# A change to a kernel

A Trainium2 kernel in Tile for eight cores. Each change is traced through the code before it is run; then its result is given, and at the end why.

## The inputs

From the reference program:

~~~python
kernel_name = 'mk_perceiver_d1_seqx_r2_522e7c'
~~~

The reference program's inputs, by name, type and shape, before any split over the cores:

~~~text
x: bfloat16 [1, 256, 512]
ctx_1024: bfloat16 [1, 25088, 512]
L0_xattn_Wq: bfloat16 [512, 512]
L0_xattn_Wk: bfloat16 [512, 512]
L0_xattn_Wv: bfloat16 [512, 512]
L0_xattn_gq: bfloat16 [32]
L0_xattn_bq: bfloat16 [32]
L0_xattn_gk: bfloat16 [32]
L0_xattn_bk: bfloat16 [32]
L0_xattn_Wp: bfloat16 [512, 512]
L0_xattn_bp: bfloat16 [512]
L0_attn_qkv_w: bfloat16 [512, 1536]
L0_attn_qkv_b: bfloat16 [1536]
L0_attn_out_w: bfloat16 [512, 512]
L0_attn_out_b: bfloat16 [512]
L0_ffn_ln_g: bfloat16 [512]
L0_ffn_ln_b: bfloat16 [512]
L0_ffn_router_w: bfloat16 [512, 8]
L0_ffn_up_W: bfloat16 [8, 512, 2048]
L0_ffn_up_b: bfloat16 [8, 2048]
L0_ffn_down_W: bfloat16 [8, 2048, 512]
L0_ffn_down_b: bfloat16 [8, 512]
L0_ffn_spec0_W: bfloat16 [2, 2048, 2048]
L0_ffn_spec0_b: bfloat16 [2, 2048]
L0_ffn_ln0_g: bfloat16 [2, 2048]
L0_ffn_ln0_b: bfloat16 [2, 2048]
L0_ffn_spec1a_W: bfloat16 [2, 2048, 1024]
L0_ffn_spec1a_b: bfloat16 [2, 1024]
L0_ffn_spec1b_W: bfloat16 [2, 1024, 2048]
L0_ffn_spec1b_b: bfloat16 [2, 2048]
L0_ffn_ln1_g: bfloat16 [2, 2048]
L0_ffn_ln1_b: bfloat16 [2, 2048]
L0_ffn_spec2_W: bfloat16 [2, 2048, 2048]
L0_ffn_spec2_b: bfloat16 [2, 2048]
~~~

## The kernel

This version passes the check below. Parts that the changes do not touch are left out, as marked.

~~~python
from contextlib import ExitStack
import ml_dtypes
import numpy as np
import concourse.bass as bass
from concourse import mybir
BF = mybir.dt.bfloat16
F32 = mybir.dt.float32
I32 = mybir.dt.int32
ACT = mybir.ActivationFunctionType
OP = mybir.AluOpType
ALL = ("core_a", "core_b", "hbm")
GRP = [list(range(8))]
AX = mybir.AxisListType.X
def input_shard_spec():
    p = "L0_ffn_"
    s = {"ctx_1024": (None, ALL, None)}
    s[p + "up_W"] = (None, None, ALL)
    s[p + "up_b"] = (None, ALL)
    s[p + "down_W"] = (None, ALL, None)
    for n in ("spec0_W", "spec1a_W", "spec1b_W", "spec2_W"):
        s[p + n] = (None, None, ALL)
    for n in ("spec0_b", "ln0_g", "ln0_b", "spec1a_b", "spec1b_b", "ln1_g", "ln1_b", "spec2_b"):
        s[p + n] = (None, ALL)
    return s
def kernel(tc, ins, outs):
    nc = tc.nc
    V, S, P, G, D = nc.vector, nc.scalar, nc.tensor, nc.gpsimd, nc.sync
    pid = nc.sync.partition_id()
    f = lambda n: ins["L0_ffn_" + n]
    xa = lambda n: ins["L0_xattn_" + n]
    la = lambda n: ins["L0_attn_" + n]
    x, ctx, out = ins["x"], ins["ctx_1024"], outs[0]
    cen = np.zeros((128, 128), np.float32)
    for g in range(4):
# ... lines 35 to 46 left out
    with es:
        W = es.enter_context(tc.sbuf_pool(name="persist", bufs=1))
        def T(shape, dt=BF, name=None):
            return W.tile(shape, dt, name=name)
        def rsqrt(pool, xin, yout, shape, iters, tag, flat=False):
            y = pool.tile(shape, F32, name=tag + "_y", tag=tag + "_y")
            t = pool.tile(shape, F32, name=tag + "_t", tag=tag + "_t")
            fl = (lambda a: a.rearrange("p a b -> p (a b)")) if flat else (lambda a: a)
            xin, yout, y, t = fl(xin), fl(yout), fl(y[:]), fl(t[:])
            V.tensor_scalar(y.bitcast(I32), xin.bitcast(I32), -0.5, float(0x5F3759DF), OP.mult, OP.add)
            for i in range(iters):
                V.scalar_tensor_tensor(t, y, -0.5, y, OP.mult, OP.mult)
                V.tensor_mul(t, t, xin)
                V.scalar_tensor_tensor(yout if i == iters - 1 else y, t, 1.5, y, OP.add, OP.mult)
        wkT, wvT = T([128, 4, 512], name="wkT"), T([128, 4, 512], name="wvT")
        wpT = T([128, 4, 512], name="wpT")
        qT = T([128, 4, 256], name="qT")
        q3 = T([128, 4, 256], name="q3")
        ones = T([128, 128], name="ones")
# ... lines 66 to 80 left out
        idf = T([128, 128], F32, name="idf")
        osb = T([128, 8, 4, 32], name="osb")
        mw = {n: T([128, 8 if n in ("up", "down") else 2, k, w], name=n) for n, k, w in
              (("up", 4, 256), ("spec1a", 16, 128), ("spec0", 16, 256), ("spec1b", 8, 256), ("spec2", 16, 256), ("down", 2, 512))}
        R = {}
# ... lines 86 to 88 left out
        A = st1.enter_context(tc.sbuf_pool(name="s1", bufs=1))
        ps0 = ExitStack()
        P0 = ps0.enter_context(tc.psum_pool(name="ps0", bufs=1))
        xn_ = A.tile([128, 2, 512], BF, name="xnat")
        wk_n = A.tile([128, 4, 512], BF, name="wk_n")
        wq_n = A.tile([128, 4, 512], BF, name="wq_n", tag="wq_n", bufs=1)
        gr = A.tile([4, 4, 32], BF, name="gr")
        rows = A.tile([80, 128], BF, name="rows")
        cT = [A.tile([128, 4, 512], BF, name="cT%d" % c, tag="cT", bufs=3) for c in range(6)]
        cTs = A.tile([128, 4, 128], BF, name="cTs")
        V.memset(ones[:], 1.0)
        S.activation(dum[:], ones[0:1, 0:1], ACT.Sigmoid)
        S.dma_start(out=cstt[:], in_=cst_d[:])
        S.dma_start(out=xn_[:], in_=x[0].rearrange("(t p) c -> p t c", p=128))
        D.dma_start(out=wq_n[:], in_=xa("Wq").rearrange("(o p) c -> p o c", p=128))
        D.dma_start(out=wk_n[:], in_=xa("Wk").rearrange("(o p) c -> p o c", p=128))
        def load_chunk(c):
            D.dma_start_transpose(out=cT[c][:], in_=ctx[0, 512 * c:512 * c + 512])
        load_chunk(0)
        D.dma_start_transpose(out=wvT[:], in_=xa("Wv")[:])
        load_chunk(1)
        for i, n in enumerate(("gq", "bq", "gk", "bk")):
            S.dma_start(out=gr[i:i + 1], in_=xa(n).rearrange("(a b d) -> a b d", a=1, b=1).to_broadcast([1, 4, 32]))
        V.memset(onesf[:], 1.0 / 512)
        G.memset(q3[:], 0.0)
        G.memset(cTs[:], 0.0)
        def mt(dt=F32, name="mt"):
            return P0.tile([128, 512] if dt == F32 else [128, 4, 128], dt, name=name, tag="mt", bufs=8)
        wqT = A.tile([128, 4, 512], BF, name="wqT")
        def prep_w(nat, dst):
            for c in range(4):
                ps = mt()
                for o in range(4):
                    P.matmul(ps[:, o * 128:o * 128 + 128], lhsT=nat[:, o, c * 128:c * 128 + 128], rhs=cent, start=True, stop=True)
                (V.tensor_copy if c % 2 else S.copy)(dst[:, c], ps[:])
        xst = A.tile([128, 2, 6], F32, name="xst")
        xmv = A.tile([128, 2, 2], F32, name="xmv")
        xln = A.tile([128, 2, 512], BF, name="xln")
        xlT = A.tile([128, 4, 256], BF, name="xlT")
# ... lines 128 to 131 left out
        for t in range(2):
            V.tensor_scalar(xln[:, t], xn_[:, t], xmv[:, t, 0:1], None, OP.subtract)
        prep_w(wq_n, wqT)
        for t in range(2):
            ps = mt(BF)
            for c in range(4):
                P.transpose(ps[:, c], xln[:, t, c * 128:c * 128 + 128], ident)
            V.tensor_copy(xlT[:, :, t * 128:t * 128 + 128], ps[:])
        ss4 = A.tile([128, 4, 16], F32, name="ss4")
        sq4 = A.tile([128, 4, 512], BF, name="sq4")
        r4 = A.tile([128, 4, 16], F32, name="r4")
        n4 = A.tile([128, 4, 512], BF, name="n4", tag="wq_n", bufs=1)
        p4 = []
        for t in range(2):
            ps = mt()
            for c in range(4):
                P.matmul(ps[:], lhsT=xlT[:, c, t * 128:t * 128 + 128], rhs=wqT[:, c], start=c == 0, stop=c == 3)
            S.activation(sq4[:, t], ps[:], ACT.Square)
            p4.append(ps)
        prep_w(wk_n, wkT)
        def cTile(t):
            return cTs[:] if t == 24 else cT[t // 4][:, :, (t % 4) * 128:(t % 4) * 128 + 128]
        for t in range(2):
            ps = mt()
            for c in range(4):
                P.matmul(ps[:], lhsT=cTile(t)[:, c], rhs=wkT[:, c], start=c == 0, stop=c == 3)
            S.activation(sq4[:, 2 + t], ps[:], ACT.Square)
            p4.append(ps)
        h32 = lambda a: a.rearrange("p (h d) -> p h d", d=32)
        xve = A.tile([128, 2], F32, name="xve")
        V.tensor_scalar(xve[:], xmv[:, :, 1], 1e-5, 1e-5, OP.add, OP.mult)
        for h in range(2):
            V.tensor_reduce(out=ss4[:, 2 * h:2 * h + 2], in_=sq4[:, 2 * h:2 * h + 2].rearrange("p t (h d) -> p t h d", d=32), axis=AX, op=OP.add)
        for t in range(2):
            V.tensor_scalar(ss4[:, t], ss4[:, t], 1 / 32, xve[:, t:t + 1], OP.mult, OP.add)
        V.tensor_scalar(ss4[:, 2:], ss4[:, 2:], 1 / 32, 1e-5, OP.mult, OP.add)
        rsqrt(A, ss4[:], r4[:], [128, 4, 16], 2, "r4", flat=True)
        for t in range(4):
            V.tensor_tensor(out=h32(n4[:, t]), in0=h32(p4[t][:]), in1=r4[:, t].unsqueeze(2).to_broadcast([128, 16, 32]), op=OP.mult)
        gps = mt(BF, "gps")
        P.transpose(gps[:, 0, :4], gr[:].rearrange("a b d -> a (b d)"), ident[:4, :4])
        V.tensor_copy(gcol[:], gps[:, 0, :4])
        V.tensor_scalar(gqs[:], gcol[:, 0:2], 32 ** -0.5, None, OP.mult)
        gk, bk = gcol[:, 2:3], gcol[:, 3:4]
        kh_t, v_t, kc_t = {}, {}, {}
        def khtile(t):
            kh_t[t] = A.tile([128, 4, 128], BF, name="kh%d" % t, tag="kh", bufs=5)
            return kh_t[t]
        for t in range(4):
            ps = mt(BF)
            for j in range(4):
                P.transpose(ps[:, j], n4[:, t, j * 128:j * 128 + 128], ident)
            if t < 2:
                V.tensor_scalar(qT[:, :, t * 128:t * 128 + 128], ps[:], gqs[:, 0:1], gqs[:, 1:2], OP.mult, OP.add)
                S.copy(q3[96:128, :, t * 128:t * 128 + 128], qT[96:128, :, t * 128:t * 128 + 128])
            else:
                V.tensor_scalar(khtile(t - 2)[:], ps[:], gk, bk, OP.mult, OP.add)
        ps0.close()
        PS = st1.enter_context(tc.psum_pool(name="ps1", bufs=1, reuse_waits="tile"))
        SR = PS.tile([128, 5, 512], F32, name="SR")
        OT = PS.tile([128, 4, 256], F32, name="OT")
        def kv(t, w, name):
            ps = PS.tile([128, 512], F32, name="kvp", tag="kvp", bufs=1)
            for c in range(4):
                P.matmul(ps[:], lhsT=cTile(t)[:, c], rhs=w[:, c], start=c == 0, stop=c == 3)
            o = A.tile([128, 512], BF, name=name, tag=name, bufs=4 if name == "vv" else 6)
            V.tensor_copy(o[:], ps[:])
            return o
        def k_step(t):
            kc_t[t] = kv(t, wkT, "kc")
            sq = A.tile([128, 512], BF, name="sq%d" % t, tag="sq", bufs=3)
            G.tensor_mul(sq[:], kc_t[t][:], kc_t[t][:])
            return sq
        def v_step(t):
            v_t[t] = kv(t, wvT, "vv")
        def k_red(sq, ss, i):
            V.tensor_reduce(out=ss[:, i], in_=h32(sq[:]), axis=AX, op=OP.add)
        def newton_ops(ss, rs, n):
            y = A.tile([128, n, 16], F32, name="ny", tag="ny", bufs=2)
            u = A.tile([128, n, 16], F32, name="nu", tag="nu", bufs=2)
            fl = lambda a: a.rearrange("p a b -> p (a b)")
            x_, y_, u_ = fl(ss[:]), fl(y[:]), fl(u[:])
            ops = [lambda: V.tensor_scalar(x_, x_, 1 / 32, 1e-5, OP.mult, OP.add),
                   lambda: V.tensor_scalar(y_.bitcast(I32), x_.bitcast(I32), -0.5, float(0x5F3759DF), OP.mult, OP.add)]
            for i in range(2):
                ops += [lambda: V.scalar_tensor_tensor(u_, y_, -0.5, y_, OP.mult, OP.mult),
                        lambda: V.tensor_mul(u_, u_, x_),
                        lambda i=i: V.scalar_tensor_tensor(fl(rs[:]) if i else y_, u_, 1.5, y_, OP.add, OP.mult)]
            return ops
        def k_norm(t, rs, i):
            kn = A.tile([128, 512], BF, name="kn%d" % t, tag="kn", bufs=3)
            G.tensor_tensor(out=h32(kn[:]), in0=h32(kc_t[t][:]), in1=rs[:, i].unsqueeze(2).to_broadcast([128, 16, 32]), op=OP.mult)
            kr = A.tile([128, 4, 128], BF, name="kr%d" % t, tag="kr", bufs=4)
            D.dma_start_transpose(out=kr[:], in_=kn[:])
            return kr
        def k_fin(t, kr):
            V.tensor_scalar(khtile(t)[:], kr[:], gk, bk, OP.mult, OP.add)
        pos = [0]
        ats = {}
        def s_row(h):
            t, jp = divmod(h, 2)
            pos[0] = (4 * h) % 5
            for jj in range(2):
                for g in range(3):
                    b, j = (pos[0] + g) % 5, 2 * jp + jj
                    P.matmul(SR[:, b, jj * 256:jj * 256 + 256], lhsT=kh_t[t][32 * g:32 * g + 32, j], rhs=qT[32 * g:32 * g + 32, j],
                             start=True, stop=True, tile_position=(32 * g, 0))
        def s_full(h):
            t, jp = divmod(h, 2)
            b = (pos[0] + 3) % 5
            for jj in range(2):
                P.matmul(SR[:, b, jj * 256:jj * 256 + 256], lhsT=kh_t[t][:, 2 * jp + jj], rhs=q3[:, 2 * jp + jj], start=True, stop=True)
        def sig(h):
            at = ats[h] = A.tile([128, 4, 512], BF, name="at%d" % h, tag="at", bufs=4)
            g = 0
            while g < 4:
                b = (pos[0] + g) % 5
                n = 2 if (g == 0 and b + 1 < 5) or (g == 1 and pos[0] == 4) else 1
                S.activation(at[:, g:g + n], SR[:, b:b + n], ACT.Sigmoid)
                g += n
        def av(h):
            t, jp = divmod(h, 2)
            for jj in range(2):
                for g in range(4):
                    j = 2 * jp + jj
                    P.matmul(OT[32 * g:32 * g + 32, j], lhsT=v_t[t][:, (4 * j + g) * 32:(4 * j + g) * 32 + 32],
                             rhs=ats[h][:, g, jj * 256:jj * 256 + 256], start=t == 0 and jj == 0, stop=t == 24,
                             tile_position=(0, 32 * g), skip_group_check=True)
        def load_rest():
            n = 0
            yield lambda: D.dma_start(out=xown[:], in_=x[0, bass.ds(pid * 32, 32), :])
            for key, ap in (("bp", xa("bp").rearrange("(a p) -> a p", p=128)),
                            ("qkb", la("qkv_b")[0:1024].rearrange("(a p) -> a p", p=128)),
                            ("ob", la("out_b").rearrange("(a p) -> a p", p=128)),
                            ("lng", f("ln_g").rearrange("(a p) -> a p", p=128)),
                            ("lnb", f("ln_b").rearrange("(a p) -> a p", p=128)),
                            *[(k, f(k).rearrange("e (i p) -> (e i) p", p=128)) for k in
                              ("up_b", "spec0_b", "ln0_g", "ln0_b", "spec1a_b", "spec1b_b", "ln1_g", "ln1_b", "spec2_b")]):
                m = ap.shape[0]
                yield lambda n=n, m=m, ap=ap: D.dma_start(out=rows[n:n + m], in_=ap)
                R[key] = n
                n += m
            R["n"] = n
            yield lambda: D.dma_start(out=vb[:], in_=la("qkv_b")[1024:1536].rearrange("(a c) -> a c", a=1))
            yield lambda: D.dma_start(out=mask[:], in_=msk_d[bass.ds(pid, 1)].rearrange("a p h q -> (a p) h q"))
            yield lambda: D.dma_start(out=idf[:], in_=idf_d[:])
            yield lambda: D.dma_start(out=rw[:], in_=f("router_w").rearrange("(c p) e -> p c e", p=128))
            yield lambda: D.dma_start(out=dnb[:], in_=f("down_b")[:])
            yield lambda: D.dma_start_transpose(out=wpT[:], in_=xa("Wp")[:])
            for h in range(2):
                yield lambda h=h: D.dma_start(out=qkvw[:, 2 * h:2 * h + 2], in_=la("qkv_w")[256 * h:256 * h + 256].rearrange("(c p) n -> p c n", p=128))
            yield lambda: D.dma_start(out=outw[:], in_=la("out_w").rearrange("(c p) n -> p c n", p=128))
            for e in range(0, 8, 2):
                yield lambda e=e: D.dma_start(out=mw["up"][:, e], in_=f("up_W")[e].rearrange("(c p) n -> p c n", p=128))
                yield lambda e=e: D.dma_start(out=mw["up"][:, e + 1], in_=f("up_W")[e + 1].rearrange("(c p) n -> p c n", p=128))
            for n, h in (("spec1a", 1), ("spec0", 2), ("spec1b", 1), ("spec2", 2)):
                k = mw[n].shape[2] // h
                for e in range(2):
                    for i in range(h):
                        yield lambda n=n, e=e, i=i, k=k: D.dma_start(out=mw[n][:, e, i * k:i * k + k], in_=f(n + "_W")[e, i * k * 128:(i + 1) * k * 128].rearrange("(k p) n -> p k n", p=128))
            for e in range(8):
                yield lambda e=e: D.dma_start(out=mw["down"][:, e], in_=f("down_W")[e].rearrange("(i p) n -> p i n", p=128))
        loads = list(load_rest())
        li = [0]
        def next_load(n=1):
            for _ in range(n):
                if li[0] < len(loads):
                    loads[li[0]]()
                    li[0] += 1
        LA = 6
        v_step(0)
        v_step(1)
        D.dma_start_transpose(out=cTs[:, :, :64], in_=ctx[0, 3072:3136])
        pend = {}
        sqs = {}
        def pair_tiles(a):
            return [t for t in (a, a + 1) if t < 25]
        for a in (2, 4):
            for t in pair_tiles(a):
                sqs[t] = k_step(t)
            ss = A.tile([128, 2, 16], F32, name="ss%d" % a, tag="ss", bufs=2)
            for i, t in enumerate(pair_tiles(a)):
                k_red(sqs[t], ss, i)
            rs = A.tile([128, 2, 16], BF, name="rs%d" % a, tag="rs", bufs=2)
            for o in newton_ops(ss, rs, 2):
                o()
            for i, t in enumerate(pair_tiles(a)):
                k_fin_kr = k_norm(t, rs, i)
                pend[t] = k_fin_kr
        nops, ss_cur, prevp = [], None, None
        fin_q = [2, 3, 4, 5]
        for h in range(50):
            t, jp = divmod(h, 2)
            if h % 4 == 0:
                if prevp is not None:
                    rs_new = A.tile([128, 2, 16], BF, name="rsl%d" % h, tag="rs", bufs=2)
                    nops = newton_ops(prevp[1], rs_new, 2)
                    npair = (prevp[0], rs_new)
                else:
                    npair = None
                a = t + LA
                ss_cur = A.tile([128, 2, 16], F32, name="ssl%d" % h, tag="ss", bufs=2) if a < 25 else None
                if ss_cur is not None and a == 24:
                    V.memset(ss_cur[:], 32.0)
            s_row(h)
            if h >= 2:
                av(h - 2)
            s_full(h)
            sig(h)
            if h % 4 in (0, 1):
                for o in nops[4 * (h % 4):4 * (h % 4) + 2]:
                    o()
            if jp == 0 and t + LA < 25:
                sqs[t + LA] = k_step(t + LA)
            if jp == 1 and t + 2 < 25:
                v_step(t + 2)
            if h % 4 in (0, 1):
                for o in nops[4 * (h % 4) + 2:4 * (h % 4) + 4]:
                    o()
            if jp == 1 and t + LA < 25:
                k_red(sqs[t + LA], ss_cur, t % 2)
            if h % 4 in (2, 3) and npair is not None:
                tt = npair[0] + h % 4 - 2
                if tt < 25:
                    pend[tt] = k_norm(tt, npair[1], h % 4 - 2)
                    fin_q.append(tt)
            if fin_q and (h < 4 or h % 4 in (0, 1)):
                if fin_q[0] in pend and fin_q[0] <= t + 5:
                    tt = fin_q.pop(0)
                    k_fin(tt, pend[tt])
            if h % 4 == 3:
                prevp = (t - 1 + LA, ss_cur) if ss_cur is not None else None
                nops = []
                npair = None
            if h % 8 == 1 and h // 8 + 2 < 6:
                load_chunk(h // 8 + 2)
            next_load(2 if h < 16 else 1 if h < 48 else 99)
            if h == 24:
                n = R["n"]
                ps = PS.tile([128, 4, 128], BF, name="rowps", tag="kvp", bufs=1)
                P.transpose(ps[:, 0, :n], rows[:n], ident[:n, :n])
                V.tensor_copy(cols[:, :n], ps[:, 0, :n])
            if h == 26:
                ps = PS.tile([128, 4, 128], BF, name="xops", tag="kvp", bufs=1)
                for c in range(4):
                    P.transpose(ps[:, c, :32], xown[:, c * 128:c * 128 + 128], ident[:32, :32])
                V.tensor_tensor(out=xTp[:], in0=ps[:, :, :32], in1=cols[:, R["bp"]:R["bp"] + 4].unsqueeze(2).to_broadcast([128, 4, 32]), op=OP.add)
        av(48)
        av(49)
        def col(k, i=0, m=1):
            return cols[:, R[k] + i:R[k] + i + m]
        V.tensor_copy(osb[:, :, 0:2].rearrange("p s j q -> p j s q"), OT[:, 0:2].rearrange("p j (s q) -> p j s q", s=8))
        S.copy(osb[:, :, 2:4].rearrange("p s j q -> p j s q"), OT[:, 2:4].rearrange("p j (s q) -> p j s q", s=8))
        S.activation(dum[:], osb[0:1, 0, 3, 0:1], ACT.Exp)
        st1.close()
        def bcast(pairs, kind):
            with tc.collective(replica_groups=GRP, shared_outs=[d for d, _, _ in pairs], sems=1) as cc:
                (r,) = cc.sems
                tot = 0
                for d, s, pat in pairs:
                    kw = dict(sizes=pat[1]) if pat[1] else {}
                    kw[kind] = pat[0]
                    tot += cc.remote_dma_broadcast_einops(d, s, remote_sem=r, **kw)
                cc.wait_inc(r, tot, acquire=[d for d, _, _ in pairs])
        AG = ("R p f -> S p R f", None)
        A2A = ("R p S f -> S p R f", None)
        PT_ = ExitStack()
        B = PT_.enter_context(tc.sbuf_pool(name="s2", bufs=1))
        PT = PT_.enter_context(tc.psum_pool(name="ps2", bufs=1))
        oall = B.tile([128, 8, 128], BF, name="oall")
        bcast([(oall[:], osb[:].rearrange("p s j q -> p s (j q)"), A2A)], "rearrange")
        def pt(name, tag="pt", shape=(128, 4, 32), dt=F32, bufs=2):
            return PT.tile(list(shape), dt, name=name, tag=tag, bufs=bufs)
        def reduce8(src, name):
            ps = pt(name)
            for r in range(8):
                P.matmul(ps[:].rearrange("p j q -> p (j q)"), lhsT=ident, rhs=src[:, r], start=r == 0, stop=r == 7)
            return ps
        ps = reduce8(oall, "osum")
        oT = B.tile([128, 4, 32], BF, name="oT")
        V.tensor_copy(oT[:], ps[:])
        def proj(w, n, src, name, off=0):
            ps = pt(name, tag="pj", shape=(128, n, 32), bufs=1)
            for o in range(n):
                for c in range(4):
                    P.matmul(ps[:, o], lhsT=w[:, c, off + o * 128:off + o * 128 + 128], rhs=src[:, c],
                             start=o == 0 and c == 0, stop=c == 3, skip_group_check=True)
            return ps
        ps = proj(wpT, 4, oT, "wp")
        x1 = B.tile([128, 4, 32], F32, name="x1")
        V.tensor_tensor(out=x1[:], in0=ps[:], in1=xTp[:], op=OP.add)
        def lnT(src, name):
# ... lines 424 to 426 left out
            d = B.tile([128, 4, 32], F32, name=name + "d")
            V.tensor_tensor(out=d[:], in0=src[:], in1=ps[:].unsqueeze(1).to_broadcast([128, 4, 32]), op=OP.subtract)
            q = B.tile([128, 4, 32], F32, name=name + "q")
            V.tensor_mul(q[:], d[:], d[:])
# ... lines 431 to 433 left out
            ve = B.tile([128, 32], F32, name=name + "ve")
            V.tensor_scalar(ve[:], ps[:], 1e-5, None, OP.add)
            r = B.tile([128, 32], F32, name=name + "r")
            rsqrt(B, ve[:], r[:], [128, 32], 3, name + "n")
            return d, r, ve
        def bc4(a):
            return a.unsqueeze(1).to_broadcast([128, 4, 32])
        d1, r1, _ = lnT(x1, "l1")
        xl = B.tile([128, 4, 32], BF, name="xl")
        V.tensor_tensor(out=xl[:], in0=d1[:], in1=bc4(r1[:]), op=OP.mult)
        ps = proj(qkvw, 8, xl, "qk")
        z = B.tile([128, 8, 32], F32, name="z")
        V.tensor_tensor(out=z[:], in0=ps[:], in1=col("qkb", 0, 8).unsqueeze(2).to_broadcast([128, 8, 32]), op=OP.add)
# ... lines 447 to 450 left out
        va = B.tile([32, 16, 33], BF, name="va")
        V.memset(va[:, :, 32:], 1.0)
        S.copy(va[:, :, :32], vps[:].rearrange("p (h d) -> p h d", d=32))
        zn = B.tile([128, 8, 32], F32, name="zn")
        V.tensor_scalar(zn[:], z[:], 0.0, None, OP.min)
        ze = B.tile([128, 8, 32], F32, name="ze")
        S.activation(ze[:], zn[:], ACT.Exp)
        S.activation(dum[:], ze[0:1, 0, 0:1], ACT.Gelu)
        qk = B.tile([128, 8, 32], BF, name="qk")
        V.scalar_tensor_tensor(qk[:].rearrange("p a b -> p (a b)"), z[:].rearrange("p a b -> p (a b)"), 0.0,
                               ze[:].rearrange("p a b -> p (a b)"), OP.max, OP.add)
        kall = B.tile([128, 8, 4, 32], BF, name="kall")
        vaug = B.tile([128, 2, 16, 33], BF, name="vaug")
# ... lines 464 to 466 left out
        kst = B.tile([128, 4, 2, 8, 16], BF, name="kst")
# ... lines 468 to 471 left out
        scs = B.tile([128, 4, 4, 2, 32], BF, name="scs")
        av = pt("av", tag="vps", shape=(128, 4, 33), bufs=1)
# ... lines 474 to 485 left out
        nr = B.tile([128, 4, 1], F32, name="nr")
        V.tensor_scalar(nr[:], av[:, :, 32:], 1e-6, None, OP.add)
        V.reciprocal(nr[:], nr[:])
        ao = B.tile([128, 4, 32], BF, name="ao")
        V.tensor_tensor(out=ao[:], in0=av[:, :, :32], in1=nr[:].to_broadcast([128, 4, 32]), op=OP.mult)
        aT = B.tile([128, 4, 32], BF, name="aT")
        V.transpose(aT[:].rearrange("p j q -> p (j q)"), ao[:].rearrange("p j q -> p (j q)"))
        ps = proj(outw, 4, aT, "ow")
        x2 = B.tile([128, 4, 32], F32, name="x2")
        V.tensor_tensor(out=x2[:], in0=ps[:], in1=x1[:], op=OP.add)
        V.tensor_tensor(out=x2[:], in0=x2[:], in1=col("ob", 0, 4).unsqueeze(2).to_broadcast([128, 4, 32]), op=OP.add)
        d2, r2, ve2 = lnT(x2, "l2")
        hid = B.tile([128, 4, 32], F32, name="hid")
        V.tensor_tensor(out=hid[:], in0=d2[:], in1=bc4(r2[:]), op=OP.mult)
        vh = B.tile([128, 32], F32, name="vh")
# ... lines 501 to 504 left out
        rh = B.tile([128, 32], F32, name="rh")
        rsqrt(B, vh[:], rh[:], [128, 32], 3, "l3")
        nxf = B.tile([128, 4, 32], F32, name="nxf")
        V.tensor_tensor(out=nxf[:], in0=hid[:], in1=bc4(rh[:]), op=OP.mult)
        V.tensor_tensor(out=nxf[:], in0=nxf[:], in1=col("lng", 0, 4).unsqueeze(2).to_broadcast([128, 4, 32]), op=OP.mult)
        nx = B.tile([128, 4, 32], BF, name="nx")
        V.tensor_tensor(out=nx[:], in0=nxf[:], in1=col("lnb", 0, 4).unsqueeze(2).to_broadcast([128, 4, 32]), op=OP.add)
        xh = W.tile([128, 4, 32], F32, name="xh")
        G.tensor_tensor(out=xh[:], in0=x2[:], in1=hid[:], op=OP.add)
        nxa = W.tile([128, 8, 4, 32], BF, name="nxa")
# ... lines 515 to 518 left out
        lgs = B.tile([32, 8], F32, name="lgs")
        V.tensor_copy(lgs[:], lg[:])
        m8 = B.tile([32, 8], F32, name="m8")
        V.max(out=m8[:], in_=lgs[:])
        mid = B.tile([32, 1], F32, name="mid")
        V.tensor_tensor(out=mid[:], in0=m8[:, 0:1], in1=m8[:, 1:2], op=OP.add)
        V.tensor_scalar(mid[:], mid[:], 0.5, None, OP.mult)
        ld = B.tile([32, 8], F32, name="ld")
# ... lines 527 to 529 left out
        wm = B.tile([32, 8], F32, name="wm")
        V.tensor_scalar(wm[:], lgs[:], m8[:, 1:2], None, OP.is_ge)
        wt = B.tile([32, 8], BF, name="wt")
        V.tensor_tensor(out=wt[:], in0=wm[:], in1=ld[:], op=OP.mult)
        ps = pt("wb", shape=(128, 8, 32))
# ... lines 535 to 537 left out
        wb = B.tile([128, 256], BF, name="wb")
        V.tensor_copy(wb[:], ps[:].rearrange("p e q -> p (e q)"))
        wB = W.tile([128, 8, 8, 32], BF, name="wB")
        bcast([(wB[:].rearrange("p r e q -> p r (e q)"), wb[:], AG)], "repeat")
        ps = pt("wtp", shape=(8, 32), dt=BF)
        P.transpose(ps[:], wt[:], ident[:32, :32])
        wT = W.tile([8, 32], BF, name="wT")
        V.tensor_copy(wT[:], ps[:])
        PT_.close()
        B = es.enter_context(tc.sbuf_pool(name="s3", bufs=1))
        PF = es.enter_context(tc.psum_pool(name="ps3", bufs=1))
        yp = PF.tile([128, 4, 256], F32, name="yp")
        def fz(name, shape=(128, 2, 256), dt=F32, tag="z", bufs=2):
            return PF.tile(list(shape), dt, name=name, tag=tag, bufs=bufs)
        def up(e, dst):
            ps = fz("up", tag="z")
            for i in range(2):
                for c in range(4):
                    P.matmul(ps[:, i], lhsT=mw["up"][:, e, c, i * 128:i * 128 + 128], rhs=nxa[:, :, c, :],
                             start=i == 0 and c == 0, stop=c == 3, skip_group_check=True)
            for i in range(2):
                S.activation(dst[:, i], ps[:, i], ACT.Gelu, bias=col("up_b", 2 * e + i))
        ydone = [0]
        def down(e, h2):
            hw = B.tile([128, 2, 256], BF, name="hw%d" % e, tag="hw", bufs=2)
            for i in range(2):
                V.tensor_tensor(out=hw[:, i].rearrange("p (r q) -> p r q", r=8), in0=h2[:, i].rearrange("p (r q) -> p r q", r=8),
                                in1=wB[:, :, e], op=OP.mult)
            for o in range(4):
                for i in range(2):
                    P.matmul(yp[:, o], lhsT=mw["down"][:, e, i, o * 128:o * 128 + 128], rhs=hw[:, i],
                             start=ydone[0] == 0 and i == 0 and o % 2 == 0, stop=False, skip_group_check=True)
            ydone[0] += 1
        def ag(src, name, tag, shape, bufs):
            dst = B.tile(shape, BF, name=name, tag=tag, bufs=bufs)
            bcast([(dst[:].rearrange("p r i q -> p r (i q)") if len(shape) == 4 else dst[:],
                    src[:].rearrange("p i q -> p (i q)") if len(shape) == 4 else src[:], AG)], "repeat")
            return dst
        def own(name, tag="h2"):
            return B.tile([128, 2, 256], BF, name=name, tag=tag, bufs=3)
        H = {}
# ... lines 579 to 586 left out
        def spec(w, Hs, nk):
            ps = fz("sp", tag="z")
            for i in range(2):
                for k in range(nk):
                    P.matmul(ps[:, i], lhsT=w[:, k, i * 128:i * 128 + 128], rhs=Hs(k), start=i == 0 and k == 0, stop=k == nk - 1,
                             skip_group_check=True)
            return ps
        def ln_stats(ps, b, name):
            zz = B.tile([128, 2, 2, 256], BF, name="zz" + name, tag="zz", bufs=4)
# ... lines 596 to 604 left out
            st = B.tile([128, 4], F32, name="st" + name, tag="st", bufs=4)
            V.tensor_copy(st[:], sp_[:].rearrange("p t k -> p (t k)"))
            return zz, ag(st, "sta" + name, "sta", [128, 8, 4], 4) if 0 else (zz, st)
        def ln_apply(zz, st, name):
            sa = B.tile([128, 8, 4], F32, name="sa" + name, tag="sa", bufs=4)
            bcast([(sa[:], st[:], AG)], "repeat")
            r = B.tile([128, 2, 2], F32, name="r" + name, tag="r", bufs=2)
            V.tensor_reduce(out=r[:].rearrange("p t k -> p (t k)"), in_=sa[:].rearrange("p r k -> p k r"), axis=AX, op=OP.add)
            V.tensor_scalar(r[:], r[:], 1 / 2048, None, OP.mult)
            vr = B.tile([128, 2], F32, name="vr" + name, tag="vr", bufs=2)
# ... lines 615 to 617 left out
            ab = B.tile([128, 2, 2], F32, name="ab" + name, tag="ab", bufs=2)
# ... lines 619 to 625 left out
            zh = B.tile([128, 2, 256], BF, name="zh" + name, tag="zh", bufs=2)
            tm = B.tile([128, 2, 256], F32, name="tm" + name, tag="tm", bufs=2)
# ... lines 628 to 631 left out
        for n, e in enumerate((1, 5)):
# ... lines 633 to 635 left out
            t = B.tile([128, 256], BF, name="t1_%d" % e, tag="t1", bufs=2)
            S.activation(t[:], ps[:], ACT.Gelu, bias=col("spec1a_b", n))
            t1[e] = B.tile([128, 8, 256], BF, name="T1_%d" % e, tag="T1", bufs=2)
# ... lines 639 to 663 left out
        ysb = B.tile([128, 8, 4, 32], BF, name="ysb")
        for h, e in ((0, V.tensor_copy), (2, S.copy)):
            e(ysb[:, :, h:h + 2].rearrange("p s j q -> p j s q"), yp[:, h:h + 2].rearrange("p j (s q) -> p j s q", s=8))
        yall = B.tile([128, 8, 128], BF, name="yall")
        bcast([(yall[:], ysb[:].rearrange("p s j q -> p s (j q)"), A2A)], "rearrange")
        ps = fz("ysum", (128, 4, 32), tag="m")
# ... lines 670 to 673 left out
        fin = B.tile([128, 4, 32], F32, name="fin")
        V.tensor_tensor(out=fin[:], in0=ps[:], in1=xh[:], op=OP.add)
        ps = fz("finT", (32, 4, 128), tag="m")
        for c in range(4):
            P.matmul(ps[:, c], lhsT=fin[:, c], rhs=idf[:], start=True, stop=True, skip_group_check=True)
        fo = B.tile([32, 512], BF, name="fo")
        V.tensor_copy(fo[:], ps[:].rearrange("p a b -> p (a b)"))
        fa = B.tile([32, 8, 512], BF, name="fa", tag="H", bufs=4)
        bcast([(fa[:], fo[:], AG)], "repeat")
        D.dma_start(out=out[0].rearrange("(r p) c -> p r c", p=32), in_=fa[:])
~~~

## The check

Each version is built for the chip and then run in the instruction-level simulator with its race detector on. The run must end, and the outputs must be finite and agree with the reference within bounds. A version can fail by a data race, a semaphore race, a deadlock, NaN or inf, wrong values, a read of memory that it has not written, or a refusal by the build. The simulator fills memory that was never written with NaN and refuses most reads of bytes that still belong to an earlier tile. Tile gives a tile its slot at its first write; tiles of one tag take their slots in the order in which the code first writes them, while other ready work may be reordered; a deadlock over slots is found when the kernel is built.

## Change 1, to the kernel above

~~~diff
--- before.py
+++ after.py
@@ -58,10 +58,9 @@
                 V.scalar_tensor_tensor(t, y, -0.5, y, OP.mult, OP.mult)
                 V.tensor_mul(t, t, xin)
                 V.scalar_tensor_tensor(yout if i == iters - 1 else y, t, 1.5, y, OP.add, OP.mult)
-        wkT, wvT = T([128, 4, 512], name="wkT"), T([128, 4, 512], name="wvT")
+        wkv = T([128, 4, 2, 512], name="wkv")
         wpT = T([128, 4, 512], name="wpT")
         qT = T([128, 4, 256], name="qT")
-        q3 = T([128, 4, 256], name="q3")
         ones = T([128, 128], name="ones")
         onesf = T([128, 128], F32, name="onesf")
         xown = T([32, 512], name="xown")
@@ -94,7 +93,7 @@
         wq_n = A.tile([128, 4, 512], BF, name="wq_n", tag="wq_n", bufs=1)
         gr = A.tile([4, 4, 32], BF, name="gr")
         rows = A.tile([80, 128], BF, name="rows")
-        cT = [A.tile([128, 4, 512], BF, name="cT%d" % c, tag="cT", bufs=3) for c in range(6)]
+        cT = [A.tile([128, 4, 512], BF, name="cT%d" % c, tag="cT", bufs=3) for c in range(12)]
         cTs = A.tile([128, 4, 128], BF, name="cTs")
         V.memset(ones[:], 1.0)
         S.activation(dum[:], ones[0:1, 0:1], ACT.Sigmoid)
@@ -103,24 +102,24 @@
         D.dma_start(out=wq_n[:], in_=xa("Wq").rearrange("(o p) c -> p o c", p=128))
         D.dma_start(out=wk_n[:], in_=xa("Wk").rearrange("(o p) c -> p o c", p=128))
         def load_chunk(c):
-            D.dma_start_transpose(out=cT[c][:], in_=ctx[0, 512 * c:512 * c + 512])
+            D.dma_start_transpose(out=cT[c][:], in_=ctx[0, 512 * (c % 6):512 * (c % 6) + 512])
         load_chunk(0)
-        D.dma_start_transpose(out=wvT[:], in_=xa("Wv")[:])
+        for jp in range(2):
+            D.dma_start_transpose(out=wkv[:, :, jp, 256:], in_=xa("Wv")[jp * 256:jp * 256 + 256])
         load_chunk(1)
         for i, n in enumerate(("gq", "bq", "gk", "bk")):
             S.dma_start(out=gr[i:i + 1], in_=xa(n).rearrange("(a b d) -> a b d", a=1, b=1).to_broadcast([1, 4, 32]))
         V.memset(onesf[:], 1.0 / 512)
-        G.memset(q3[:], 0.0)
         G.memset(cTs[:], 0.0)
         def mt(dt=F32, name="mt"):
             return P0.tile([128, 512] if dt == F32 else [128, 4, 128], dt, name=name, tag="mt", bufs=8)
         wqT = A.tile([128, 4, 512], BF, name="wqT")
-        def prep_w(nat, dst):
+        def prep_w(nat, dst, v=lambda a: a):
             for c in range(4):
                 ps = mt()
                 for o in range(4):
                     P.matmul(ps[:, o * 128:o * 128 + 128], lhsT=nat[:, o, c * 128:c * 128 + 128], rhs=cent, start=True, stop=True)
-                (V.tensor_copy if c % 2 else S.copy)(dst[:, c], ps[:])
+                (V.tensor_copy if c % 2 else S.copy)(dst(c), v(ps[:]))
         xst = A.tile([128, 2, 6], F32, name="xst")
         xmv = A.tile([128, 2, 2], F32, name="xmv")
         xln = A.tile([128, 2, 512], BF, name="xln")
@@ -131,7 +130,7 @@
             V.bn_aggr(out=xmv[:, t], in_=xst[:, t])
         for t in range(2):
             V.tensor_scalar(xln[:, t], xn_[:, t], xmv[:, t, 0:1], None, OP.subtract)
-        prep_w(wq_n, wqT)
+        prep_w(wq_n, lambda c: wqT[:, c])
         for t in range(2):
             ps = mt(BF)
             for c in range(4):
@@ -148,14 +147,26 @@
                 P.matmul(ps[:], lhsT=xlT[:, c, t * 128:t * 128 + 128], rhs=wqT[:, c], start=c == 0, stop=c == 3)
             S.activation(sq4[:, t], ps[:], ACT.Square)
             p4.append(ps)
-        prep_w(wk_n, wkT)
-        def cTile(t):
-            return cTs[:] if t == 24 else cT[t // 4][:, :, (t % 4) * 128:(t % 4) * 128 + 128]
-        for t in range(2):
+        prep_w(wk_n, lambda c: wkv[:, c, :, :256], lambda a: a.rearrange("p (j n) -> p j n", j=2))
+        def cTile(u):
+            p, t = divmod(u, 25)
+            return cTs[:] if t == 24 else cT[6 * p + t // 4][:, :, (t % 4) * 128:(t % 4) * 128 + 128]
+        def kv_mm(ps, u):
+            for c in range(4):
+                for g in range(4):
+                    P.matmul(ps[32 * g:32 * g + 32], lhsT=cTile(u)[:, c, 32 * g:32 * g + 32], rhs=wkv[:, c, u // 25],
+                             start=c == 0, stop=c == 3, tile_position=(0, 32 * g), skip_group_check=True)
+        kvt = {}
+        def kv_tile(a):
+            kvt[a] = A.tile([128, 2, 512], BF, name="kv%d" % a, tag="kv", bufs=8)
+            return kvt[a]
+        for u in range(4):
+            if u % 2 == 0:
+                kv_tile(u)
             ps = mt()
-            for c in range(4):
-                P.matmul(ps[:], lhsT=cTile(t)[:, c], rhs=wkT[:, c], start=c == 0, stop=c == 3)
-            S.activation(sq4[:, 2 + t], ps[:], ACT.Square)
+            kv_mm(ps, u)
+            S.activation(sq4[:, 2 + u // 2, (u % 2) * 256:(u % 2) * 256 + 256], ps[:, :256], ACT.Square)
+            V.tensor_copy(kvt[u - u % 2][:, u % 2, 256:], ps[:, 256:])
             p4.append(ps)
         h32 = lambda a: a.rearrange("p (h d) -> p h d", d=32)
         xve = A.tile([128, 2], F32, name="xve")
@@ -166,97 +177,99 @@
             V.tensor_scalar(ss4[:, t], ss4[:, t], 1 / 32, xve[:, t:t + 1], OP.mult, OP.add)
         V.tensor_scalar(ss4[:, 2:], ss4[:, 2:], 1 / 32, 1e-5, OP.mult, OP.add)
         rsqrt(A, ss4[:], r4[:], [128, 4, 16], 2, "r4", flat=True)
-        for t in range(4):
+        for t in range(2):
             V.tensor_tensor(out=h32(n4[:, t]), in0=h32(p4[t][:]), in1=r4[:, t].unsqueeze(2).to_broadcast([128, 16, 32]), op=OP.mult)
+        for u in range(4):
+            V.tensor_tensor(out=h32(n4[:, 2 + u // 2, (u % 2) * 256:(u % 2) * 256 + 256]), in0=h32(p4[2 + u][:, :256]),
+                            in1=r4[:, 2 + u // 2, (u % 2) * 8:(u % 2) * 8 + 8].unsqueeze(2).to_broadcast([128, 8, 32]), op=OP.mult)
         gps = mt(BF, "gps")
         P.transpose(gps[:, 0, :4], gr[:].rearrange("a b d -> a (b d)"), ident[:4, :4])
         V.tensor_copy(gcol[:], gps[:, 0, :4])
         V.tensor_scalar(gqs[:], gcol[:, 0:2], 32 ** -0.5, None, OP.mult)
         gk, bk = gcol[:, 2:3], gcol[:, 3:4]
-        kh_t, v_t, kc_t = {}, {}, {}
-        def khtile(t):
-            kh_t[t] = A.tile([128, 4, 128], BF, name="kh%d" % t, tag="kh", bufs=5)
-            return kh_t[t]
+        kh_t = {}
+        def khtile(a):
+            kh_t[a] = A.tile([128, 4, 128], BF, name="kh%d" % a, tag="kh", bufs=5)
+            return kh_t[a]
         for t in range(4):
             ps = mt(BF)
             for j in range(4):
                 P.transpose(ps[:, j], n4[:, t, j * 128:j * 128 + 128], ident)
             if t < 2:
                 V.tensor_scalar(qT[:, :, t * 128:t * 128 + 128], ps[:], gqs[:, 0:1], gqs[:, 1:2], OP.mult, OP.add)
-                S.copy(q3[96:128, :, t * 128:t * 128 + 128], qT[96:128, :, t * 128:t * 128 + 128])
             else:
-                V.tensor_scalar(khtile(t - 2)[:], ps[:], gk, bk, OP.mult, OP.add)
+                V.tensor_scalar(khtile(2 * t - 4)[:], ps[:], gk, bk, OP.mult, OP.add)
+        for u in range(4, 8):
+            if u % 2 == 0:
+                kv_tile(u)
+            ps = mt()
+            kv_mm(ps, u)
+            S.copy(kvt[u - u % 2][:, u % 2], ps[:])
         ps0.close()
         PS = st1.enter_context(tc.psum_pool(name="ps1", bufs=1, reuse_waits="tile"))
-        SR = PS.tile([128, 5, 512], F32, name="SR")
-        OT = PS.tile([128, 4, 256], F32, name="OT")
-        def kv(t, w, name):
+        def kv_step(u):
+            if u % 2 == 0:
+                kv_tile(u)
             ps = PS.tile([128, 512], F32, name="kvp", tag="kvp", bufs=1)
-            for c in range(4):
-                P.matmul(ps[:], lhsT=cTile(t)[:, c], rhs=w[:, c], start=c == 0, stop=c == 3)
-            o = A.tile([128, 512], BF, name=name, tag=name, bufs=4 if name == "vv" else 6)
-            V.tensor_copy(o[:], ps[:])
-            return o
-        def k_step(t):
-            kc_t[t] = kv(t, wkT, "kc")
-            sq = A.tile([128, 512], BF, name="sq%d" % t, tag="sq", bufs=3)
-            G.tensor_mul(sq[:], kc_t[t][:], kc_t[t][:])
-            return sq
-        def v_step(t):
-            v_t[t] = kv(t, wvT, "vv")
-        def k_red(sq, ss, i):
-            V.tensor_reduce(out=ss[:, i], in_=h32(sq[:]), axis=AX, op=OP.add)
-        def newton_ops(ss, rs, n):
-            y = A.tile([128, n, 16], F32, name="ny", tag="ny", bufs=2)
-            u = A.tile([128, n, 16], F32, name="nu", tag="nu", bufs=2)
+            kv_mm(ps, u)
+            V.tensor_copy(kvt[u - u % 2][:, u % 2], ps[:])
+        sq_t, ss_t, rs_t, kr_t = {}, {}, {}, {}
+        def k_sq(a):
+            sq_t[a] = A.tile([128, 2, 256], BF, name="sq%d" % a, tag="sq", bufs=2)
+            G.tensor_mul(sq_t[a][:], kvt[a][:, :, :256], kvt[a][:, :, :256])
+        def k_red(a):
+            s_ = a // 4
+            if a % 4 == 0:
+                ss_t[s_] = A.tile([128, 2, 16], F32, name="ss%d" % s_, tag="ss", bufs=2)
+                if a == 48:
+                    V.memset(ss_t[s_][:], 32.0)
+            V.tensor_reduce(out=ss_t[s_][:, (a // 2) % 2], in_=sq_t[a][:].rearrange("p u (h d) -> p (u h) d", d=32), axis=AX, op=OP.add)
+        def newton_ops(s_):
+            rs_t[s_] = A.tile([128, 2, 16], BF, name="rs%d" % s_, tag="rs", bufs=2)
+            y = A.tile([128, 32], F32, name="ny", tag="ny", bufs=2)
+            w = A.tile([128, 32], F32, name="nu", tag="nu", bufs=2)
             fl = lambda a: a.rearrange("p a b -> p (a b)")
-            x_, y_, u_ = fl(ss[:]), fl(y[:]), fl(u[:])
+            x_, y_, u_, o_ = fl(ss_t[s_][:]), y[:], w[:], fl(rs_t[s_][:])
             ops = [lambda: V.tensor_scalar(x_, x_, 1 / 32, 1e-5, OP.mult, OP.add),
                    lambda: V.tensor_scalar(y_.bitcast(I32), x_.bitcast(I32), -0.5, float(0x5F3759DF), OP.mult, OP.add)]
             for i in range(2):
                 ops += [lambda: V.scalar_tensor_tensor(u_, y_, -0.5, y_, OP.mult, OP.mult),
                         lambda: V.tensor_mul(u_, u_, x_),
-                        lambda i=i: V.scalar_tensor_tensor(fl(rs[:]) if i else y_, u_, 1.5, y_, OP.add, OP.mult)]
+                        lambda i=i: V.scalar_tensor_tensor(o_ if i else y_, u_, 1.5, y_, OP.add, OP.mult)]
             return ops
-        def k_norm(t, rs, i):
-            kn = A.tile([128, 512], BF, name="kn%d" % t, tag="kn", bufs=3)
-            G.tensor_tensor(out=h32(kn[:]), in0=h32(kc_t[t][:]), in1=rs[:, i].unsqueeze(2).to_broadcast([128, 16, 32]), op=OP.mult)
-            kr = A.tile([128, 4, 128], BF, name="kr%d" % t, tag="kr", bufs=4)
-            D.dma_start_transpose(out=kr[:], in_=kn[:])
-            return kr
-        def k_fin(t, kr):
-            V.tensor_scalar(khtile(t)[:], kr[:], gk, bk, OP.mult, OP.add)
-        pos = [0]
-        ats = {}
-        def s_row(h):
-            t, jp = divmod(h, 2)
-            pos[0] = (4 * h) % 5
-            for jj in range(2):
-                for g in range(3):
-                    b, j = (pos[0] + g) % 5, 2 * jp + jj
-                    P.matmul(SR[:, b, jj * 256:jj * 256 + 256], lhsT=kh_t[t][32 * g:32 * g + 32, j], rhs=qT[32 * g:32 * g + 32, j],
-                             start=True, stop=True, tile_position=(32 * g, 0))
-        def s_full(h):
-            t, jp = divmod(h, 2)
-            b = (pos[0] + 3) % 5
-            for jj in range(2):
-                P.matmul(SR[:, b, jj * 256:jj * 256 + 256], lhsT=kh_t[t][:, 2 * jp + jj], rhs=q3[:, 2 * jp + jj], start=True, stop=True)
-        def sig(h):
-            at = ats[h] = A.tile([128, 4, 512], BF, name="at%d" % h, tag="at", bufs=4)
-            g = 0
-            while g < 4:
-                b = (pos[0] + g) % 5
-                n = 2 if (g == 0 and b + 1 < 5) or (g == 1 and pos[0] == 4) else 1
-                S.activation(at[:, g:g + n], SR[:, b:b + n], ACT.Sigmoid)
-                g += n
-        def av(h):
-            t, jp = divmod(h, 2)
+        def k_norm(a):
+            kn = A.tile([128, 2, 256], BF, name="kn%d" % a, tag="kn", bufs=3)
+            r = rs_t[a // 4][:, (a // 2) % 2].rearrange("p (u h) -> p u h", u=2)
+            for u in range(2):
+                G.tensor_tensor(out=h32(kn[:, u]), in0=h32(kvt[a][:, u, :256]), in1=r[:, u].unsqueeze(2).to_broadcast([128, 8, 32]), op=OP.mult)
+            kr_t[a] = A.tile([128, 4, 128], BF, name="kr%d" % a, tag="kr", bufs=3)
+            D.dma_start_transpose(out=kr_t[a][:], in_=kn[:].rearrange("p u n -> p (u n)"))
+        def k_fin(a):
+            V.tensor_scalar(khtile(a)[:], kr_t[a][:], gk, bk, OP.mult, OP.add)
+        ats, ot = {}, {}
+        def s_row(u):
+            kh = kh_t[u - u % 2]
+            X = [PS.tile([128, 2, 512], F32, name="sp", tag="sp", bufs=3) for _ in range(2)]
             for jj in range(2):
                 for g in range(4):
-                    j = 2 * jp + jj
-                    P.matmul(OT[32 * g:32 * g + 32, j], lhsT=v_t[t][:, (4 * j + g) * 32:(4 * j + g) * 32 + 32],
-                             rhs=ats[h][:, g, jj * 256:jj * 256 + 256], start=t == 0 and jj == 0, stop=t == 24,
+                    r = slice(32 * g, 32 * g + 32)
+                    P.matmul(X[g // 2][:, g % 2, jj * 256:jj * 256 + 256], lhsT=kh[r, 2 * (u % 2) + jj], rhs=qT[r, 2 * (u // 25) + jj],
+                             start=True, stop=True, tile_position=(32 * g, 0))
+            at = ats[u] = A.tile([128, 4, 512], BF, name="at%d" % u, tag="at", bufs=4)
+            for i in range(2):
+                S.activation(at[:, 2 * i:2 * i + 2], X[i][:], ACT.Sigmoid)
+        def av(u):
+            jp, t = divmod(u, 25)
+            if t == 0:
+                ot[jp] = PS.tile([128, 2, 256], F32, name="OT%d" % jp, tag="OT", bufs=1)
+            vv = kvt[u - u % 2]
+            for jj in range(2):
+                for g in range(4):
+                    P.matmul(ot[jp][32 * g:32 * g + 32, jj], lhsT=vv[:, u % 2, 256 + (4 * jj + g) * 32:256 + (4 * jj + g) * 32 + 32],
+                             rhs=ats[u][:, g, jj * 256:jj * 256 + 256], start=t == 0 and jj == 0, stop=t == 24,
                              tile_position=(0, 32 * g), skip_group_check=True)
+            if t == 24:
+                V.tensor_copy(osb[:, :, 2 * jp:2 * jp + 2].rearrange("p s j q -> p j s q"), ot[jp][:].rearrange("p j (s q) -> p j s q", s=8))
         def load_rest():
             n = 0
             yield lambda: D.dma_start(out=xown[:], in_=x[0, bass.ds(pid * 32, 32), :])
@@ -298,80 +311,56 @@
                 if li[0] < len(loads):
                     loads[li[0]]()
                     li[0] += 1
-        LA = 6
-        v_step(0)
-        v_step(1)
         D.dma_start_transpose(out=cTs[:, :, :64], in_=ctx[0, 3072:3136])
-        pend = {}
-        sqs = {}
-        def pair_tiles(a):
-            return [t for t in (a, a + 1) if t < 25]
-        for a in (2, 4):
-            for t in pair_tiles(a):
-                sqs[t] = k_step(t)
-            ss = A.tile([128, 2, 16], F32, name="ss%d" % a, tag="ss", bufs=2)
-            for i, t in enumerate(pair_tiles(a)):
-                k_red(sqs[t], ss, i)
-            rs = A.tile([128, 2, 16], BF, name="rs%d" % a, tag="rs", bufs=2)
-            for o in newton_ops(ss, rs, 2):
-                o()
-            for i, t in enumerate(pair_tiles(a)):
-                k_fin_kr = k_norm(t, rs, i)
-                pend[t] = k_fin_kr
-        nops, ss_cur, prevp = [], None, None
-        fin_q = [2, 3, 4, 5]
+        for a in (4, 6):
+            k_sq(a)
+            k_red(a)
+        for o in newton_ops(1):
+            o()
+        for a in (4, 6):
+            k_norm(a)
+        nxt = 8
+        nops = []
+        chunk = 2
         for h in range(50):
-            t, jp = divmod(h, 2)
-            if h % 4 == 0:
-                if prevp is not None:
-                    rs_new = A.tile([128, 2, 16], BF, name="rsl%d" % h, tag="rs", bufs=2)
-                    nops = newton_ops(prevp[1], rs_new, 2)
-                    npair = (prevp[0], rs_new)
-                else:
-                    npair = None
-                a = t + LA
-                ss_cur = A.tile([128, 2, 16], F32, name="ssl%d" % h, tag="ss", bufs=2) if a < 25 else None
-                if ss_cur is not None and a == 24:
-                    V.memset(ss_cur[:], 32.0)
             s_row(h)
             if h >= 2:
                 av(h - 2)
-            s_full(h)
-            sig(h)
-            if h % 4 in (0, 1):
-                for o in nops[4 * (h % 4):4 * (h % 4) + 2]:
-                    o()
-            if jp == 0 and t + LA < 25:
-                sqs[t + LA] = k_step(t + LA)
-            if jp == 1 and t + 2 < 25:
-                v_step(t + 2)
-            if h % 4 in (0, 1):
-                for o in nops[4 * (h % 4) + 2:4 * (h % 4) + 4]:
-                    o()
-            if jp == 1 and t + LA < 25:
-                k_red(sqs[t + LA], ss_cur, t % 2)
-            if h % 4 in (2, 3) and npair is not None:
-                tt = npair[0] + h % 4 - 2
-                if tt < 25:
-                    pend[tt] = k_norm(tt, npair[1], h % 4 - 2)
-                    fin_q.append(tt)
-            if fin_q and (h < 4 or h % 4 in (0, 1)):
-                if fin_q[0] in pend and fin_q[0] <= t + 5:
-                    tt = fin_q.pop(0)
-                    k_fin(tt, pend[tt])
             if h % 4 == 3:
-                prevp = (t - 1 + LA, ss_cur) if ss_cur is not None else None
-                nops = []
-                npair = None
-            if h % 8 == 1 and h // 8 + 2 < 6:
-                load_chunk(h // 8 + 2)
-            next_load(2 if h < 16 else 1 if h < 48 else 99)
+                nops = newton_ops((h + 5) // 4) if (h + 5) // 4 <= 12 else []
+            mine, nops = nops[:4], nops[4:]
+            for o in mine[:2]:
+                o()
+            for _ in range(2 if h < 2 else 1):
+                if nxt < 50:
+                    kv_step(nxt)
+                    if nxt % 2:
+                        k_sq(nxt - 1)
+                    nxt += 1
+            for o in mine[2:]:
+                o()
+            if h % 4 in (1, 2):
+                a = h + 7 if h % 4 == 1 else h + 8
+                if a < 50:
+                    k_red(a)
+            if h % 4 == 0 and h:
+                for a in (h + 4, h + 6):
+                    if a < 50:
+                        k_norm(a)
+            if h % 4 in (2, 3):
+                a = h + 2 if h % 4 == 2 else h + 3
+                if a < 50:
+                    k_fin(a)
+            p_, t_ = divmod(nxt - 1, 25)
+            if chunk < 12 and 6 * p_ + min(t_, 23) // 4 >= chunk - 2 + (1 if t_ < 0 else 0):
+                load_chunk(chunk)
+                chunk += 1
+            next_load(2 if h < 16 else 1 if h < 46 else 99)
             if h == 24:
                 n = R["n"]
                 ps = PS.tile([128, 4, 128], BF, name="rowps", tag="kvp", bufs=1)
                 P.transpose(ps[:, 0, :n], rows[:n], ident[:n, :n])
                 V.tensor_copy(cols[:, :n], ps[:, 0, :n])
-            if h == 26:
                 ps = PS.tile([128, 4, 128], BF, name="xops", tag="kvp", bufs=1)
                 for c in range(4):
                     P.transpose(ps[:, c, :32], xown[:, c * 128:c * 128 + 128], ident[:32, :32])
@@ -380,8 +369,6 @@
         av(49)
         def col(k, i=0, m=1):
             return cols[:, R[k] + i:R[k] + i + m]
-        V.tensor_copy(osb[:, :, 0:2].rearrange("p s j q -> p j s q"), OT[:, 0:2].rearrange("p j (s q) -> p j s q", s=8))
-        S.copy(osb[:, :, 2:4].rearrange("p s j q -> p j s q"), OT[:, 2:4].rearrange("p j (s q) -> p j s q", s=8))
         S.activation(dum[:], osb[0:1, 0, 3, 0:1], ACT.Exp)
         st1.close()
         def bcast(pairs, kind):
~~~

### Trace

1. The diff in order.
- Persist: `wkT`, `wvT` and `q3` go; `wkv` [128, 4, 2, 512] arrives.
- `cT`: 12 names under tag "cT", still `bufs=3`; `load_chunk` takes `c % 6` for the DRAM rows; `Wv` arrives in two transposes into `wkv[:, :, jp, 256:]`.
- `prep_w` takes a destination function and a view.
- `cTile(u)`, `kv_mm` (four column tiles) and `kv_tile` (tag "kv", 8 slots) are new; u = 0 to 3 run in the prologue through "mt" tiles.
- `n4` is built from six PSUM tiles; `kh` is kept per pair; u = 4 to 7 also run in the prologue.
- Pool `ps1`: "kvp" 1 slot, "sp" 3 slots of two banks, "OT" 1 slot.
- `k_red`, `k_norm`, `k_fin`, `s_row` and `av` are re-indexed by u or by pair; `k_sq` is new, and `newton_ops` takes `s_`, a group of two pairs.
- The main loop has a new schedule for `kv_step`, `load_chunk` and the normalisation; `osb` is written in `av`.

2. Shapes of the weights. `Wv[jp * 256:jp * 256 + 256]` is [256, 512]; its transpose is [128, 4, 256], the shape of `wkv[:, :, jp, 256:]`. `prep_w` views a [128, 512] PSUM tile as [128, 2, 256], matching `wkv[:, c, :, :256]`. For each jp the rhs `wkv[:, c, jp]` is K for 256 columns, then V for 256. Both halves have writers before u = 0. Agrees.

3. Does splitting one matmul into column tiles break accumulation? `kv_mm` writes `ps[32 * g:32 * g + 32]` at `tile_position=(0, 32 * g)` with `start=c == 0`. The Trainium skill's PSUM page says a first matmul clears the bits of its bank over only the quadrants it writes, and that groups in different quadrants are independent. Different column tiles may share a bank. Each quadrant gets four matmuls, the first with start, so the sums stand.

4. Could the "mt" slots lock? `p4` holds two tiles, then `prep_w(wk_n, ...)` passes four through, then u = 0 to 3 add four to `p4`: six held of eight when `n4` needs them. Slots come from a free pool, so two remain for the later tiles to pass through. In strict rotation the third u tile would land on `p4[0]`, but the allocator is a free pool. Closed on that basis.

5. PSUM of `ps1`: "sp" 3 × 2 banks, "kvp" 1, "OT" 2 × 256 × 4 = 2048 bytes, one bank; total eight. In `av`, start is set at t = 0, jj = 0 for each quadrant; jj = 1 finds cleared bits and overwrites. The second `OT` at u = 25 waits for the copy traced at u = 24, which precedes it. The copy is VectorE from PSUM to SBUF, legal.

6. Pairs and layout. u = 24 and 25 share pair 24: u = 24 is (jp 0, t 24) and u = 25 is (jp 1, t 0). The transposed pair gives block `2 * (u % 2) + jj`, and the query block is `2 * (u // 25) + jj`. At u = 24 that is blocks 0, 1 with queries 0, 1; at u = 25, blocks 2, 3 with queries 2, 3. Consistent.

7. Normalisation schedule. At h = 0, `k_sq(8)`; at h = 1, `k_sq(10)` and `k_red(8)`; at h = 2, `k_red(10)`. At h = 3, `newton_ops(2)` issues four operations and at h = 4 the last four, then `k_norm(8)` and `k_norm(10)`. `k_fin(8)` is at h = 6 and `k_fin(10)` at h = 7, ahead of `s_row(8)`. Pairs 4 and 6 finish at h = 2 and 3, ahead of h = 4. At the end: u = 49 is projected at h = 39, `k_red(48)` at h = 41 after its memset, Newton at 43 and 44, `k_norm(48)` at 44, `k_fin(48)` at 46. Every producer is traced first.

8. "kv" slots. Pairs 0 to 14 fill eight slots by h = 4; pair 16 is first written at h = 6, after `av(0)` and `av(1)` at h = 2 and 3. No cycle appears.

9. Is each context chunk loaded before `kv_mm` reads it? Before the loop the printed calls are `load_chunk(0)` and `load_chunk(1)`, covering t = 0 to 7. The prologue stops at u = 7. The loop starts with `nxt = 8` and `chunk = 2`.
 Trip h = 0: `for _ in range(2 if h < 2 else 1)` calls `kv_step(8)`. `cTile(8)` has `divmod(8, 25)` = (0, 8) and returns a slice of `cT[0 + 8 // 4]` = `cT[2]`. `kv_step(9)` reads `cT[2]` too.
 Only further down the same trip come `p_, t_ = divmod(nxt - 1, 25)` = (0, 9), the test 2 >= 0, and `load_chunk(chunk)` with chunk = 2. That is the first write of `cT[2]`.

10. Can anything else write `cT[2]` earlier, or can the scheduler move the load ahead? No other printed line writes a `cT` tile. The entries of `load_rest` write `xown`, `rows`, weights and constants. Dependencies follow the order of tracing: a load traced after the read is a write after read, so it must follow the matmul. No semaphore can order the matmul after that load. Removed from the old loop was a schedule in which `load_chunk(2)` ran at h = 1 and t = 8 was first read at h = 4; the faster projection, two per trip at the start, lost that lead. The suspicion stands on every schedule.

11. Later chunks. h = 1 projects 10 and 11, also from `cT[2]`, and loads chunk 3; h = 2 projects 12 from chunk 3 and loads 4; h = 3 loads 5 after the readers of `cT[2]`. Chunk 6 loads at u = 16, chunk 7 at u = 20, chunk 8 at u = 25 and chunk 11 at u = 37, before readers at 25, 29, 33 and 45. Their reuse of the three slots follows the last reads. Only chunk 2 is late.

12. Late loads: `rows` and `xown` are issued two per trip in the first sixteen trips, before the h = 24 transposes. "rowps" and "xops" pass through the single "kvp" slot in turn. Closed.

13. Weighing. The one fault found is certain: `kv_step(8)` reads `cT[2]` before any line has written it. The tile has no slot at that read, since a slot comes with the first write, so the builder could stop first with a slot complaint; the nature of the fault remains a read of unwritten memory. The forecast is a failure by an unwritten read; a build refusal or a slot deadlock is the less likely way for it to show.

Verdict before the run: it reads memory that it has not written, or goes out of bounds (chance of passing: 4 in 100).

### Result

The version read memory that it had not written, or went out of bounds.

~~~text
concourse.bass_interp.WorkerFailure: Worker process crashed during simulation: 1 (exit code 1), 2 (exit code 1), 3 (exit code 1), 4 (exit code 1), 5 (exit code 1), 6 (exit code 1), 7 (exit code 1), 8 (exit code 1)
Worker 1 raised RuntimeError: Attempt to read data for sbuf tensor cT2_140 (id: 39) accessed memory that's uninitialized
(The other workers' errors are in this exception's `raised`, and on stderr.)
~~~

## Trying a fix

Step 9 found this fault. Worker 1's tensor `cT2_140` (id 39) is `cT[2]`, read by `kv_step(8)` before `load_chunk(2)`; all eight workers crashed. The repair must trace that load before the loop and start `chunk` at 3, so that it is not issued twice.

~~~diff
--- before.py
+++ after.py
@@ -312,4 +312,5 @@
                     loads[li[0]]()
                     li[0] += 1
+        load_chunk(2)
         D.dma_start_transpose(out=cTs[:, :, :64], in_=ctx[0, 3072:3136])
         for a in (4, 6):
@@ -322,5 +323,5 @@
         nxt = 8
         nops = []
-        chunk = 2
+        chunk = 3
         for h in range(50):
             s_row(h)
~~~

Chunk 2 takes the third "cT" slot before `kv_step(8)`. Chunks 3, 4 and 5 then load at h = 0, 1 and 2, after the traced reads of chunks 0, 1 and 2; chunk 3 is first read at h = 2. Chunks 6 to 11 keep their trips. No space is added. The failing version already passed the build, so slots are a small risk; the main one is a wrong value or race that the early crash hid. Chance of passing: 87 in 100.

The patched version passed the check.

The run confirms the cause and that no second fault stops the check; the patched version was not run on a chip. It cures the fault: the load is now the traced producer of what `kv_step(8)` and `kv_step(9)` read. Nothing of the change is given up. Chunks 3 to 5 move one trip earlier, which no run tested alone.

## Why change 1 failed

Tile takes dependencies from the traced order, so a load written below a read is a write after that read and cannot be its producer. That a read of unwritten memory fails comes from the check. Before the change the old loop loaded chunk 2 three trips ahead of its first reader. A chip (not run) would be harmed too: by the code's own order, the projections of u = 8 and 9 would take whatever bytes the slot held.

The trace in hindsight. The forecast before the run was right. Step 9 decided it, and step 10 closed the way out by reordering. Step 13's "the builder could stop first with a slot complaint" did not happen: the simulator was reading a placed sbuf tensor. That also settles the doubt over a build refusal or slot deadlock. Step 4 relied on slots coming from a free pool; the failing version did build, so its eight "mt" slots did not lock. The loading trips recounted in step 11 hold for the failing version: chunk 6 after u = 16, chunk 8 after u = 25, chunk 11 after u = 37. In the patched version these three keep their trips, while chunks 3 to 5 load one trip earlier. Step 10's reason for the lost lead, two projections per trip, is wrong: even at one per trip `kv_step(8)` would stand above the load in trip h = 0, because the loop starts at `nxt = 8`.

To carry over. When a change makes a loop consume tiles faster or starts it further on, run its trips by hand from the first on and check that the load of each chunk is traced above its first reader, not merely in the same trip.
